# A change to a kernel

A Trainium2 kernel in Tile for eight cores. Each change is traced through the code before it is run; then its result is given, and at the end why.

## The inputs

From the reference program:

~~~python
kernel_name = 'mk_decoder_postln_d1_seqx_r8_56c187'
~~~

The reference program's inputs, by name, type and shape, before any split over the cores:

~~~text
x: bfloat16 [16, 128, 128]
ctx_1024: bfloat16 [16, 128, 128]
L0_attn_W_Q: bfloat16 [16, 64, 128]
L0_attn_b_Q: bfloat16 [16, 64]
L0_attn_W_K: bfloat16 [16, 64, 128]
L0_attn_b_K: bfloat16 [16, 64]
L0_attn_W_V: bfloat16 [16, 64, 128]
L0_attn_b_V: bfloat16 [16, 64]
L0_attn_W_O: bfloat16 [16, 128, 64]
L0_attn_b_O: bfloat16 [128]
L0_xattn_Wq: bfloat16 [1024, 128]
L0_xattn_bq: bfloat16 [1024]
L0_xattn_Wk: bfloat16 [1024, 128]
L0_xattn_bk: bfloat16 [1024]
L0_xattn_Wv: bfloat16 [1024, 128]
L0_xattn_bv: bfloat16 [1024]
L0_xattn_Wo: bfloat16 [128, 1024]
L0_xattn_bo: bfloat16 [128]
L0_ffn_routing_token: bfloat16 [128]
L0_ffn_light_gamma: bfloat16 [128]
L0_ffn_light_w1: bfloat16 [128, 64]
L0_ffn_light_b1: bfloat16 [64]
L0_ffn_light_w2: bfloat16 [64, 128]
L0_ffn_light_b2: bfloat16 [128]
L0_ffn_heavy_gamma: bfloat16 [128]
L0_ffn_heavy_w1: bfloat16 [128, 512]
L0_ffn_heavy_b1: bfloat16 [512]
L0_ffn_heavy_w2: bfloat16 [512, 128]
L0_ffn_heavy_b2: bfloat16 [128]
~~~

## The kernel

This version passes the check below.

~~~python
from concourse import mybir, bass
from concourse.masks import make_identity
BF = mybir.dt.bfloat16
F32 = mybir.dt.float32
I32 = mybir.dt.int32
ACT = mybir.ActivationFunctionType
ALU = mybir.AluOpType
AX = mybir.AxisListType
NB = 2
BIG = 1.0e30
SHIFT = 40.0
LO, HI = 1.0e-30, 1.0e30
CH = ((0, 1, 4, 5), (2, 3, 6, 7))
ORDER = (
    "Qp1 Qp0 Kp1 Ke1 Qe1 RTp Kp0 Qe0 Sp01 CXp CXe Vp0 RTe Ke0 Sp00 Se01 Ve0 WOp Vp1 Se00 Ap01 Ap00 WOe "
    "An01 An00 CSp Ve1 Sp11 XVp0 OTp0 CSe OTe0 Se11 Sp10 XKp1 Yr0 Se10 Ap10 XKe1 XVe0 Ap11 Yp0 An10 An11 "
    "Yst0 XKp0 OTp1 XQb0 OTe1 XVp1 XVd0 Ypow0 X10 XKe0 X1Tp0 Yr1 X1Te0 XSm01 XQp0 XVe1 XQe10 Yp1 XSm00 "
    "XKswap XQe00 XVd1 XSp01 GAp Yst1 Ypow1 XSp00 X11 XQb1 XSe01 GAe X1Tp1 XAp01 X1Te1 XSe00 GAv XQp1 "
    "XSm11 XQe11 XAn01 XAp00 XQe01 XSm10 XAn00 XSp11 XSp10 XOTp0 XWp XSe11 XSe10 XAp11 XWe XOTe0 XAn11 "
    "XAp10 Hb1 XYr0 XYp0 XAn10 XOTp1 GAw XYst0 XOTe1 Hb0 XYr1 XYpow0 XN0 XYp1 XYst1 XYpow1 X20 NTp0 NTe0 "
    "XN1 Hp0 NTp1 X21 TL He0 FYr0 NTe1 Hp1 FLv FYp0 He1 FYr1 FYp1 FYst0 FYst1 FYpow0 Yo0 FLp FYpow1 Yo1 "
    "FLe"
).split()
def input_shard_spec():
    sh = (("core_a", "core_b", "hbm"), None, None)
    return {"x": sh, "ctx_1024": sh}
def kernel(tc, ins, outs):
    nc = tc.nc
    V, S, G, PE = nc.vector, nc.scalar, nc.gpsimd, nc.tensor
    out = outs[0][:, :, :]
    ins = {k: v[tuple([slice(None)] * len(v.shape))] for k, v in ins.items()}
    with tc.sbuf_pool(name="sb", bufs=1) as sb, tc.psum_pool(name="ps", bufs=1) as ps:
        def big(name, dt=F32, shape=(128, 1024)):
            return ps.tile(list(shape), dt, name=name, tag="big", bufs=3)
        def small(name, dt=F32, shape=(128, 512)):
            return ps.tile(list(shape), dt, name=name, tag="sm", bufs=2)
        def cp(eng, o, i):
            if eng is S:
                S.copy(o, i)
            else:
                V.tensor_copy(o, i)
        def tload(name, src, eng, shape=(128, 1024), part=None):
            t = sb.tile(list(shape), BF, name=name)
            eng.dma_start_transpose(out=t[:], in_=src)
            return t
        def load(name, shape, src, eng):
            t = sb.tile(shape, BF, name=name)
            eng.dma_start(out=t[:], in_=src)
            return t
        warm = sb.tile([128, 512], BF, name="warm")
        V.memset(warm[:], 0.0)
        ident = sb.tile([128, 128], BF, name="ident")
        R = sb.tile([128, 128], BF, name="R")
        R2 = sb.tile([128, 128], BF, name="R2")
        w1l = sb.tile([128, 128], BF, name="w1l")
        w2l = sb.tile([128, 128], BF, name="w2l")
        G.memset(R[:], 0.0)
        make_identity(nc, ident[:])
        G.memset(R2[:], 0.0)
        G.memset(w1l[:], 0.0)
        G.memset(w2l[:], 0.0)
        x_sb = load("x_sb", [128, NB, 128], ins["x"].rearrange("b s d -> s b d"), nc.scalar)
        wqT = tload("wqT", ins["L0_attn_W_Q"].rearrange("h k d -> (h k) d"), nc.sync)
        bqT = load("bqT", [128, 8], ins["L0_attn_b_Q"].rearrange("(c i) k -> (i k) c", i=2), nc.scalar)
        wkT = tload("wkT", ins["L0_attn_W_K"].rearrange("h k d -> (h k) d"), nc.sync)
        ctx_sb = load("ctx_sb", [128, NB, 128], ins["ctx_1024"].rearrange("b s d -> s b d"), nc.scalar)
        wvT = tload("wvT", ins["L0_attn_W_V"].rearrange("h k d -> (h k) d"), nc.sync)
        wc = sb.tile([128, 8, 2, 64], BF, name="wc")
        for i in range(2):
            nc.scalar.dma_start(out=wc[:, :, i, :], in_=ins["L0_attn_W_O"][8 * i:8 * i + 8].rearrange("c d k -> d c k"))
        xkwT = tload("xkwT", ins["L0_xattn_Wk"], nc.sync)
        xvwT = tload("xvwT", ins["L0_xattn_Wv"], nc.sync)
        bvb = load("bvb", [128, 1024], ins["L0_xattn_bv"].unsqueeze(0).to_broadcast([128, 1024]), nc.sync)
        xqwT = tload("xqwT", ins["L0_xattn_Wq"], nc.sync)
        xwo_n = load("xwo_n", [128, 1024], ins["L0_xattn_Wo"], nc.sync)
        w1h = load("w1h", [128, 512], ins["L0_ffn_heavy_w1"], nc.sync)
        w2h = load("w2h", [128, 4, 128], ins["L0_ffn_heavy_w2"].rearrange("(c p) d -> p c d", p=128), nc.sync)
        r_xbk, r_xbv, r_xbq, r_bv, r_fin = 0, 16, 32, 40, 48
        r_b1, r_gam = 4, 9
        def row(t, r0, n, src, eng, c1=128):
            eng.dma_start(out=t[r0:r0 + n, 0:c1], in_=src)
        def dup(src):
            return src.rearrange("(h k) -> h k", k=64).unsqueeze(1).to_broadcast([16, 2, 64])
        G.dma_start(out=R[r_bv:r_bv + 8, :].rearrange("c (i k) -> c i k", i=2),
                            in_=ins["L0_attn_b_V"].rearrange("(i c) k -> c i k", i=2))
        row(R, r_fin + 0, 1, ins["L0_attn_b_O"].unsqueeze(0), G)
        G.dma_start(out=R[r_xbk:r_xbk + 16, :].rearrange("h (i k) -> h i k", i=2), in_=dup(ins["L0_xattn_bk"]))
        row(R, r_xbq, 8, ins["L0_xattn_bq"].rearrange("(h k) -> h k", k=128), G)
        row(R, r_fin + 1, 1, ins["L0_xattn_bo"].unsqueeze(0), G)
        row(R2, r_gam + 0, 1, ins["L0_ffn_heavy_gamma"].unsqueeze(0), G)
        row(R2, r_gam + 1, 1, ins["L0_ffn_light_gamma"].unsqueeze(0), G)
        row(R2, r_b1, 4, ins["L0_ffn_heavy_b1"].rearrange("(c p) -> c p", p=128), G)
        row(R2, r_b1 + 4, 1, ins["L0_ffn_light_b1"].unsqueeze(0), G, 64)
        row(R2, 2, 1, ins["L0_ffn_heavy_b2"].unsqueeze(0), G)
        row(R2, 3, 1, ins["L0_ffn_light_b2"].unsqueeze(0), G)
        G.dma_start(out=w1l[:, 0:64], in_=ins["L0_ffn_light_w1"])
        G.dma_start(out=w2l[0:64, :], in_=ins["L0_ffn_light_w2"])
        nshift = sb.tile([128, 1], F32, name="nshift")
        V.memset(nshift[:], -SHIFT)
        mhalf = sb.tile([128, 2], F32, name="mhalf")
        G.memset(mhalf[:], -0.5)
        ones = sb.tile([128, 2], F32, name="ones")
        G.memset(ones[:], 1.0)
        v_sb = sb.tile([128, NB, 16, 66], BF, name="v_sb")
        xv = sb.tile([128, NB, 16, 66], BF, name="xv")
        G.memset(v_sb[:, :, :, 64:66], 1.0)
        G.memset(xv[:, :, :, 64:66], 1.0)
        scr = sb.tile([128, 2], F32, name="scr")
        S.activation(scr[:, 0:1], nshift[:], ACT.Exp)
        mr8 = sb.tile([128, 8], BF, name="mr8")
        V.tensor_scalar(mr8[:], ident[:, 0:8], 1.0, BIG, op0=ALU.subtract, op1=ALU.mult)
        mlt = sb.tile([128, 16, 8], BF, name="mlt")
        V.tensor_copy(mlt[:], ident[:, 0:8].unsqueeze(1).to_broadcast([128, 16, 8]))
        ml = mlt[:].rearrange("p g s -> p (g s)")
        mr = mr8[:].unsqueeze(1).to_broadcast([128, 64, 8])
        rc_all = sb.tile([128, 64], F32, name="rc_all")
        def warmup(n, p=None):
            p = p or small("warm_p")
            for _ in range(n):
                PE.matmul(p[:, 0:512], warm[:, 0:128], warm[:], start=True, stop=True)
        def mm(o, l, r, start=False):
            PE.matmul(o, l, r, start=start, stop=True, skip_group_check=True)
        def rowsel(r):
            return ident[:, r:r + 1].to_broadcast([128, 128])
        warmup(6)
        def transpose2(name, src):
            p = small(name + "_p", BF, (128, 256))
            o = sb.tile([128, 256], BF, name=name)
            for b in range(NB):
                PE.transpose(p[:, b * 128:(b + 1) * 128], src[:, b, :], ident[:])
            V.tensor_copy(o[:], p[:])
            return o
        xT = transpose2("xT", x_sb)
        warmup(2)
        qT = sb.tile([128, 8, 256], BF, name="qT")
        kT = sb.tile([128, 8, 256], BF, name="kT")
        RT = sb.tile([128, 128], BF, name="RT")
        cst = sb.tile([128, 128], BF, name="cst")
        woT = sb.tile([128, 8, 128], BF, name="woT")
        xwoT = sb.tile([128, 8, 128], BF, name="xwoT")
        ctxT = sb.tile([128, 256], BF, name="ctxT")
        xkA = sb.tile([128, 16, 16, 8], BF, name="xkA")
        xkB = sb.tile([128, 16, 16, 8], BF, name="xkB")
        x1 = sb.tile([128, NB, 128], BF, name="x1")
        x2 = sb.tile([128, NB, 128], BF, name="x2")
        xn = sb.tile([128, NB, 128], BF, name="xn")
        y = sb.tile([128, NB, 128], BF, name="y")
        every = sb.tile([128, 8, 256], BF, name="every")
        gam = sb.tile([128, 2], F32, name="gam")
        fl = sb.tile([1, 1], I32, name="fl")
        st = {}
        def tmp(name, shape, dt=BF, bufs=2):
            return sb.tile(shape, dt, name=name, tag=name, bufs=bufs)
        def once(key, name, shape):
            if key not in st:
                st[key] = tmp(name, shape)
            return st[key]
        def flat(t):
            return t.rearrange("p a b -> p (a b)")
        def transpose8(dst, srcs):
            for c in range(8):
                PE.transpose(dst[:, c * 128:(c + 1) * 128], srcs(c), ident[:])
        def Qp(g, wT=None):
            p = st["Q", g] = big("q_p")
            for j, c in enumerate(CH[g]):
                mm(p[:, j * 256:(j + 1) * 256], (wT or wqT)[:, c * 128:(c + 1) * 128], xT[:], start=(j % 2 == 0))
        def split(o, p, g):
            return (o[:].rearrange("p (x g y) t -> p g x y t", x=2, g=2)[:, g],
                    p[:].rearrange("p (x y t) -> p x y t", x=2, y=2))
        def Qe(g):
            dst, src = split(qT, st["Q", g], g)
            bias = bqT[:].rearrange("p (x g y) -> p g x y", x=2, g=2)[:, g]
            for x in range(2):
                V.tensor_tensor(dst[:, x], src[:, x], bias[:, x].unsqueeze(2).to_broadcast([128, 2, 256]), op=ALU.add)
        def Kp(g):
            p = st["K", g] = big("k_p")
            for j, c in enumerate(CH[g]):
                mm(p[:, j * 256:(j + 1) * 256], wkT[:, c * 128:(c + 1) * 128], xT[:], start=(j % 2 == 0))
        def Ke(g):
            dst, src = split(kT, st["K", g], g)
            for x in range(2):
                S.copy(dst[:, x], src[:, x])
        def Vp(b):
            p = st["V", b] = big("v_p")
            for j in range(2):
                mm(p[:, j * 512:(j + 1) * 512], xT[:, b * 128:(b + 1) * 128], wvT[:, j * 512:(j + 1) * 512], start=True)
        def Ve(b):
            cp((V, S)[b], v_sb[:, b, :, 0:64], st["V", b][:].rearrange("p (h k) -> p h k", k=64))
        def sa_op(t, b, u, c):
            return t[64 * u:64 * u + 64, c, b * 128:(b + 1) * 128]
        def Sp(b, g, safe=False):
            p = st["S", b, g] = big("sa_s")
            for w in range(4):
                for u in range(2):
                    c = CH[g][w]
                    mm(p[:, u * 512 + w * 128:u * 512 + (w + 1) * 128], sa_op(kT, b, u, c), sa_op(qT, b, u, c), start=(w == 0))
            if safe:
                for r in range(8):
                    mm(p[:, r * 128:(r + 1) * 128], rowsel(g * 8 + r), st["mT", b][:])
        def expo(p, dst, safe):
            if safe:
                S.activation(dst, p, ACT.Exp, scale=0.125)
            else:
                S.activation(dst, p, ACT.Exp, scale=0.125, bias=nshift[:])
        def Se(b, g, safe=False):
            expo(st["S", b, g][:], once(("pT", b), "sa_pT", [128, 2, 2, 512])[:, g].rearrange("p u t -> p (u t)"), safe)
        def Ap(b, g):
            p = st["A", b, g] = big("sa_o")
            for u in range(2):
                for w in range(4):
                    mm(p[:, u * 512 + w * 66:u * 512 + w * 66 + 65], st["pT", b][:, g, u, w * 128:(w + 1) * 128],
                       v_sb[:, b, 2 * CH[g][w] + u, 0:65], start=(w == 0))
        def normalise(p, dst, rc):
            pv = p[:].rearrange("p (u f) -> p u f", u=2)[:, :, 0:264].rearrange("p u (w k) -> p u w k", k=66)
            V.reciprocal(rc.rearrange("p (u w) -> p u w", u=2), pv[:, :, :, 64])
            for u in range(2):
                V.tensor_tensor(dst[:, u], pv[:, u, :, 0:64].rearrange("p (i y) k -> p i y k", i=2),
                                rc[:, u * 4:u * 4 + 4].rearrange("p (i y) -> p i y", i=2).unsqueeze(3).to_broadcast([128, 2, 2, 64]),
                                op=ALU.mult)
        def An(b, g):
            on = once(("on", b), "sa_on", [128, 8, 2, 64])
            normalise(st["A", b, g], on[:].rearrange("p (g y u) i k -> p g u i y k", g=2, u=2)[:, g],
                      rc_all[:, 16 * b + 8 * g:16 * b + 8 * g + 8])
        def OTp(b):
            p = st["OT", b] = small("oT_p", BF, (128, 1024))
            on = st["on", b][:].rearrange("p c i k -> p c (i k)")
            transpose8(p, lambda c: on[:, c])
        def OTe(b):
            st["oT", b] = tmp("oT", [128, 8, 128])
            V.tensor_copy(flat(st["oT", b][:]), st["OT", b][:])
        def oproj(p, oT, w):
            for c in range(8):
                mm(p[:], oT[:, c, :], w[:, c, :])
        def Yr(b):
            p = st["y", b] = small("sa_y", F32, (128, 128))
            mm(p[:], xT[:, b * 128:(b + 1) * 128], ident[:], start=True)
            mm(p[:], ident[:], cst[:])
        def Yp(b):
            oproj(st["y", b], st["oT", b], woT)
        def stats(b):
            p = st["y", b]
            s6 = tmp("ln_st", [128, 6], F32, 4)
            V.bn_stats(s6[:], p[:])
            mv = st["mv", b] = tmp("ln_mv", [128, 2], F32, 4)
            V.bn_aggr(mv[:], s6[:])
            vv = st["vv", b] = tmp("ln_v", [128, 2], F32, 4)
            V.tensor_scalar_add(vv[:, 0:1], mv[:, 1:2], 1e-5)
        def rsqrt(b, n):
            vv = st["vv", b]
            G.tensor_tensor(vv[:, 0:n], vv[:, 0:n], mhalf[:, 0:n], op=ALU.pow)
        def centred(b, dst, j):
            V.tensor_scalar(dst[:, b, :], st["y", b][:], st["mv", b][:, 0:1], st["vv", b][:, j:j + 1],
                            op0=ALU.subtract, op1=ALU.mult)
        Yst, Ypow = stats, lambda b: rsqrt(b, 1)
        def X1(b):
            centred(b, x1, 0)
        def RTp():
            p = st["RT"] = small("RT_p", BF, (128, 128))
            PE.transpose(p[:], R[:], ident[:])
        def RTe():
            V.tensor_copy(RT[:], st["RT"][:])
        def WOp():
            p = st["WO"] = small("wo_p", BF, (128, 1024))
            transpose8(p, lambda c: wc[:, c].rearrange("d i k -> d (i k)"))
        def WOe():
            V.tensor_copy(flat(woT[:]), st["WO"][:])
        def CSp():
            p = st["CS"] = small("cst_p", F32, (128, 128))
            mm(p[:], rowsel(r_fin), R[:], start=True)
            for c in range(8):
                mm(p[:], RT[:, r_bv + c:r_bv + c + 1].to_broadcast([128, 128]), woT[:, c, :])
        def CSe():
            V.tensor_copy(cst[:], st["CS"][:])
        def CXp():
            p = st["CX"] = small("ctx_p", BF, (128, 256))
            for b in range(NB):
                PE.transpose(p[:, b * 128:(b + 1) * 128], ctx_sb[:, b, :], ident[:])
        def CXe():
            V.tensor_copy(ctxT[:], st["CX"][:])
        def XWp():
            p = st["XW"] = small("xwo_p", BF, (128, 1024))
            transpose8(p, lambda c: xwo_n[:, c * 128:(c + 1) * 128])
        def XWe():
            S.copy(flat(xwoT[:]), st["XW"][:])
        def XKp(g):
            p = st["XK", g] = big("px")
            for j in range(2):
                h0 = g * 8 + j * 4
                mm(p[:, j * 512:(j + 1) * 512], R[:],
                   ident[:, r_xbk + h0:r_xbk + h0 + 4].unsqueeze(2).to_broadcast([128, 4, 128]), start=True)
            for j in range(8):
                for b in range(NB):
                    mm(p[64 * b:64 * b + 64, j * 128:(j + 1) * 128], xkwT[:, (g * 8 + j) * 64:(g * 8 + j + 1) * 64],
                       ctxT[:, b * 128:(b + 1) * 128])
        def XKe(g):
            S.copy(xkA[:, :, g * 8:(g + 1) * 8, :], st["XK", g][:].rearrange("p (h s i) -> p i h s", h=8, s=8))
        def XKswap():
            nc.sync.dma_start(out=xkB[0:64], in_=xkA[64:128])
            nc.sync.dma_start(out=xkB[64:128], in_=xkA[0:64])
        def xkop(b, hh, si):
            t = xkA if hh == b else xkB
            return t[64 * hh:64 * hh + 64, si].rearrange("p h s -> p (h s)")
        def XVp(b):
            p = st["XV", b] = big("xv_p")
            for j in range(2):
                mm(p[:, j * 512:(j + 1) * 512], ctxT[:, b * 128:(b + 1) * 128], xvwT[:, j * 512:(j + 1) * 512], start=True)
        def XVe(b):
            vx = st["vx", b] = sb.tile([128, 16, 64], BF, name="vx%d" % b)
            for j in range(2):
                c = slice(j * 512, (j + 1) * 512)
                V.tensor_tensor(flat(vx[:])[:, c], st["XV", b][:, c], bvb[:, c], op=ALU.add)
        def XVd(b):
            dv = nc.dram_tensor("dv%d" % b, [16, 128, 64], BF)[:, :, :]
            nc.sync.dma_start(out=dv.rearrange("g t k -> t g k"), in_=st["vx", b][:])
            nc.sync.dma_start(out=xv[:, b, :, 0:64], in_=dv.rearrange("g (s i) k -> (g s) i k", s=8))
        def X1Tp(b):
            p = st["X1T", b] = small("x1T_p", BF, (128, 128))
            PE.transpose(p[:], x1[:, b, :], ident[:])
        def X1Te(b):
            st["x1T", b] = tmp("x1T", [128, 128])
            V.tensor_copy(st["x1T", b][:], st["X1T", b][:])
        def XQb(b):
            p = st["XQ", b] = big("xq_p")
            for j in range(2):
                mm(p[:, j * 512:(j + 1) * 512], R[:],
                   ident[:, r_xbq + 4 * j:r_xbq + 4 * j + 4].unsqueeze(2).to_broadcast([128, 4, 128]), start=True)
        def XQp(b):
            for h in range(8):
                mm(st["XQ", b][:, h * 128:(h + 1) * 128], xqwT[:, h * 128:(h + 1) * 128], st["x1T", b][:])
        def XQe0(b):
            once(("xq", b), "xq", [128, 16, 8, 8])
            cp(V, st["xq", b][:, :, 0:4, :], st["XQ", b][:, 0:512].rearrange("p (h s i) -> p i h s", h=4, s=8))
        def XQe1(b):
            once(("xq", b), "xq", [128, 16, 8, 8])
            cp(S, st["xq", b][:, :, 4:8, :], st["XQ", b][:, 512:1024].rearrange("p (h s i) -> p i h s", h=4, s=8))
        def xqop(b, hh, si):
            return st["xq", b][64 * hh:64 * hh + 64, si].rearrange("p h s -> p (h s)")
        def XSm(b, g):
            p = st["XS", b, g] = big("xa_s")
            for hh in range(2):
                mm(p[:, hh * 512:(hh + 1) * 512], ml, mr, start=True)
        def XSp(b, g, safe=False):
            p = st["XS", b, g]
            for w in range(8):
                for hh in range(2):
                    mm(p[:, hh * 512 + w * 64:hh * 512 + (w + 1) * 64], xkop(b, hh, g * 8 + w), xqop(b, hh, g * 8 + w))
            if safe:
                for w in range(8):
                    for hh in range(2):
                        mm(p[:, hh * 512 + w * 64:hh * 512 + (w + 1) * 64], rowsel(g * 8 + w),
                           st["mT", b][:, 64 * hh:64 * hh + 64])
        def XSe(b, g, safe=False):
            once(("xpT", b), "xa_pT", [128, 2, 8, 8, 2, 8])
            expo(st["XS", b, g][:].rearrange("p (u x s) -> p u x s", u=2, s=8),
                 st["xpT", b][:, g].rearrange("p i h u s -> p u (i h) s"), safe)
        def XAp(b, g):
            p = st["XA", b, g] = big("xa_o")
            for w in range(8):
                c0 = (w // 4) * 512 + (w % 4) * 66
                mm(p[:, c0:c0 + 65], st["xpT", b][:, g, w].rearrange("p h u s -> p (h u s)"),
                   xv[:, b, g * 8 + w, 0:65], start=(w % 4 == 0))
        def XAn(b, g):
            on = once(("xon", b), "xa_on", [128, 8, 2, 64])
            normalise(st["XA", b, g], on[:].rearrange("p (g u i) y k -> p g u i y k", g=2, u=2)[:, g],
                      rc_all[:, 32 + 16 * b + 8 * g:32 + 16 * b + 8 * g + 8])
        def XOTp(b):
            p = st["OT", b] = small("oT_p", BF, (128, 1024))
            on = st["xon", b][:].rearrange("p c i k -> p c (i k)")
            transpose8(p, lambda c: on[:, c])
        XOTe = OTe
        def XYr(b):
            p = st["y", b] = small("xa_y", F32, (128, 128))
            mm(p[:], ident[:], x1[:, b, :], start=True)
            mm(p[:], rowsel(r_fin + 1), R[:])
        def XYp(b):
            oproj(st["y", b], st["oT", b], xwoT)
        def XYst(b):
            stats(b)
            vv = st["vv", b]
            V.tensor_scalar(vv[:, 1:2], vv[:, 0:1], 1e-24 / 128.0, st["mv", b][:, 1:2], op0=ALU.mult, op1=ALU.max)
        def XYpow(b):
            rsqrt(b, 2)
        def XN(b):
            centred(b, xn, 1)
        def X2(b):
            centred(b, x2, 0)
        def NTp(b):
            p = st["NT", b] = small("xnT_p", BF, (128, 128))
            PE.transpose(p[:], xn[:, b, :], ident[:])
        def NTe(b):
            st["xnT", b] = tmp("xnT", [128, 128])
            V.tensor_copy(st["xnT", b][:], st["NT", b][:])
        def Hb(b):
            p = st["H", b] = big("ff_h")
            mm(p[:, 0:512], R2[:], ident[:, r_b1:r_b1 + 4].unsqueeze(2).to_broadcast([128, 4, 128]), start=True)
            mm(p[:, 512:640], R2[:], ident[:, r_b1 + 4:r_b1 + 5].to_broadcast([128, 128]), start=True)
        def Hp(b):
            p = st["H", b]
            for c in range(4):
                mm(p[:, c * 128:(c + 1) * 128], w1h[:, c * 128:(c + 1) * 128], st["xnT", b][:])
            mm(p[:, 512:640], w1l[:], st["xnT", b][:])
        def He(b):
            st["hh", b] = tmp("hh", [128, 5, 128])
            S.activation(flat(st["hh", b][:]), st["H", b][:, 0:640], ACT.Gelu)
        def FYr(b):
            p = st["y", b] = small("ff_y", F32, (128, 128))
            mm(p[:], ident[:], x2[:, b, :], start=True)
            for r in (2, 3):
                mm(p[:], rowsel(r), R2[:])
        def FYp(b):
            p, hh = st["y", b], st["hh", b]
            for c in range(4):
                mm(p[:], hh[:, c, :], w2h[:, c, :])
            mm(p[:], hh[:, 4, :], w2l[:])
        FYst, FYpow = stats, lambda b: rsqrt(b, 1)
        def Yo(b):
            centred(b, y, 0)
        def GAv():
            V.tensor_copy(every[:, 0, 0:2], R2[:, 0:2])
        def GAp():
            p = st["GA"] = small("gp", BF, (128, 128))
            PE.transpose(p[:], R2[:], ident[:])
        def GAe():
            V.tensor_copy(gam[:], st["GA"][:, r_gam:r_gam + 2])
        def GAw():
            G.tensor_scalar_mul(w1h[:], w1h[:], gam[:, 0:1])
            G.tensor_scalar_mul(w1l[:], w1l[:], gam[:, 1:2])
        def FLv():
            cl = st["cl"] = sb.tile([128, 64], F32, name="cl")
            V.tensor_scalar(cl[:], rc_all[:], LO, HI, op0=ALU.max, op1=ALU.min)
            V.tensor_tensor(cl[:], cl[:], rc_all[:], op=ALU.not_equal)
        def FLp():
            p = st["FL"] = small("flp", F32, (1, 64))
            PE.matmul(p[:], ones[:, 0:1], st["cl"][:], start=True, stop=True)
        def FLe():
            fls = sb.tile([1, 1], F32, name="fls")
            V.tensor_reduce(out=fls[:], in_=st["FL"][:], axis=AX.X, op=ALU.add)
            V.tensor_copy(fl[:], fls[:])
        steps = {k: f for k, f in locals().items() if callable(f)}
        def step(name):
            k = len(name)
            while name[:k] not in steps:
                k -= 1
            steps[name[:k]](*(int(c) for c in name[k:]))
        E = mybir.EngineType
        with tc.manual_schedule(engines={E.PE, E.Activation, E.DVE, E.Pool}):
            for name in ORDER:
                if name != "TL":
                    step(name)
        def transposed_max(b, nm):
            mp = small("mp", BF, (128, 128))
            PE.transpose(mp[:], nm[:], ident[:])
            st["mT", b] = tmp("mT", [128, 128])
            V.tensor_copy(st["mT", b][:], mp[:])
        def sa_max(b):
            nm = tmp("nm", [128, 128])
            V.memset(nm[:], 0.0)
            for g in range(2):
                p = big("sa_n")
                for w in range(4):
                    for u in range(2):
                        c = CH[g][w]
                        mm(p[:, u * 512 + w * 128:u * 512 + (w + 1) * 128], sa_op(qT, b, u, c), sa_op(kT, b, u, c), start=(w == 0))
                V.tensor_reduce(out=nm[:, g * 8:g * 8 + 8], in_=p[:].rearrange("p (a t) -> p a t", t=128),
                                axis=AX.X, op=ALU.max, negate=True)
            transposed_max(b, nm)
        def xa_max(b):
            nm = tmp("nm", [128, 128])
            V.memset(nm[:], 0.0)
            for q4 in range(4):
                p = big("xa_n")
                for hh in range(2):
                    mm(p[:, hh * 512:(hh + 1) * 512], ml, mr, start=True)
                    for w in range(4):
                        mm(p[64 * hh:64 * hh + 64, hh * 512 + w * 128:hh * 512 + (w + 1) * 128],
                           xqop(b, hh, q4 * 4 + w), xkop(b, hh, q4 * 4 + w))
                for hh in range(2):
                    pr = slice(64 * hh, 64 * hh + 64)
                    V.tensor_reduce(out=nm[pr, q4 * 4:q4 * 4 + 4],
                                    in_=p[pr, hh * 512:(hh + 1) * 512].rearrange("p (a t) -> p a t", t=128),
                                    axis=AX.X, op=ALU.max, negate=True)
            transposed_max(b, nm)
        bad = nc.values_load(fl[0:1, 0:1], min_val=0, max_val=128 * 64)
        with tc.If(bad > 0):
            for b in range(NB):
                for k in ("pT", "on", "xq", "xpT", "xon"):
                    st.pop((k, b))
                sa_max(b)
                for g in range(2):
                    Sp(b, g, True)
                    Se(b, g, True)
                for g in range(2):
                    Ap(b, g)
                    An(b, g)
                for f in (OTp, OTe, Yr, Yp, Yst, Ypow, X1, X1Tp, X1Te, XQb, XQp, XQe0, XQe1):
                    f(b)
                xa_max(b)
                for g in range(2):
                    XSm(b, g)
                    XSp(b, g, True)
                    XSe(b, g, True)
                for g in range(2):
                    XAp(b, g)
                    XAn(b, g)
                for f in (XOTp, XOTe, XYr, XYp, XYst, XYpow, XN, X2, NTp, NTe, Hb, Hp, He, FYr, FYp, FYst, FYpow, Yo):
                    f(b)
        with tc.collective(replica_groups=[list(range(8))], shared_outs=[every[:]], sems=1) as cc:
            (recv,) = cc.sems
            cc.remote_dma_broadcast_einops(every[:], y[:].rearrange("p b d -> p (b d)"), remote_sem=recv,
                                           repeat="R p f -> S p R f")
            cc.wait_inc(recv, 16, acquire=[every[:]])
        nc.sync.dma_start(out=out.rearrange("(r b) s d -> s (r b) d", r=8),
                          in_=every[:].rearrange("p r (b d) -> p (r b) d", d=128))
~~~

## The check

Each version is built for the chip and then run in the instruction-level simulator with its race detector on. The run must end, and the outputs must be finite and agree with the reference within bounds. A version can fail by a data race, a semaphore race, a deadlock, NaN or inf, wrong values, a read of memory that it has not written, or a refusal by the build. The simulator fills memory that was never written with NaN and refuses most reads of bytes that still belong to an earlier tile. Tile gives a tile its slot at its first write; tiles of one tag take their slots in the order in which the code first writes them, while other ready work may be reordered; a deadlock over slots is found when the kernel is built.

## Change 1, to the kernel above

~~~diff
--- before.py
+++ after.py
@@ -12,14 +12,13 @@
 LO, HI = 1.0e-30, 1.0e30
 CH = ((0, 1, 4, 5), (2, 3, 6, 7))
 ORDER = (
-    "Qp1 Qp0 Kp1 Ke1 Qe1 RTp Kp0 Qe0 Sp01 CXp CXe Vp0 RTe Ke0 Sp00 Se01 Ve0 WOp Vp1 Se00 Ap01 Ap00 WOe "
-    "An01 An00 CSp Ve1 Sp11 XVp0 OTp0 CSe OTe0 Se11 Sp10 XKp1 Yr0 Se10 Ap10 XKe1 XVe0 Ap11 Yp0 An10 An11 "
-    "Yst0 XKp0 OTp1 XQb0 OTe1 XVp1 XVd0 Ypow0 X10 XKe0 X1Tp0 Yr1 X1Te0 XSm01 XQp0 XVe1 XQe10 Yp1 XSm00 "
-    "XKswap XQe00 XVd1 XSp01 GAp Yst1 Ypow1 XSp00 X11 XQb1 XSe01 GAe X1Tp1 XAp01 X1Te1 XSe00 GAv XQp1 "
-    "XSm11 XQe11 XAn01 XAp00 XQe01 XSm10 XAn00 XSp11 XSp10 XOTp0 XWp XSe11 XSe10 XAp11 XWe XOTe0 XAn11 "
-    "XAp10 Hb1 XYr0 XYp0 XAn10 XOTp1 GAw XYst0 XOTe1 Hb0 XYr1 XYpow0 XN0 XYp1 XYst1 XYpow1 X20 NTp0 NTe0 "
-    "XN1 Hp0 NTp1 X21 TL He0 FYr0 NTe1 Hp1 FLv FYp0 He1 FYr1 FYp1 FYst0 FYst1 FYpow0 Yo0 FLp FYpow1 Yo1 "
-    "FLe"
+    "Qp0 Qp1 Qe0 Qe1 Kp0 Kp1 Ke0 WOp Sp00 Vp0 WOe Ke1 Vp1 Se00 Sp01 Ve1 Ve0 CXp Se01 RTp Ap00 RTe An00 "
+    "Sp11 CXe CSp Se11 Ap01 Sp10 CSe Yr0 An01 XVp0 Se10 GAv OTp0 Ap10 XVe0 OTe0 XKp1 An10 Yp0 Ap11 Yst0 "
+    "XKe1 An11 XKp0 XKe0 Ypow0 X10 XVp1 OTp1 X1Tp0 XQb0 X1Te0 OTe1 Yr1 XQp0 Yp1 GAp XVe1 GAe XVw0 Yst1 "
+    "XKswap Ypow1 XSm00 XQe10 XQe00 X11 XWp XSm01 XKs XSp00 X1Tp1 XQb1 X1Te1 XQp1 XVd0 XVw1 XQe01 XSp01 "
+    "XWe XSe00 XQe11 XAp00 XSe01 XSm11 XSp11 XAp01 XAn00 XSm10 XVd1 XSp10 GAw XAn01 XSe11 XAp11 XOTp0 "
+    "XSe10 XYr0 XAn11 XOTe0 XAp10 XAn10 XYp0 XOTp1 TL XYst0 XOTe1 XYr1 XYpow0 XYp1 XN0 X20 NTp0 Hb0 XYst1 "
+    "XYpow1 NTe0 Hp0 Hb1 He0 FYa XN1 FYr0 X21 NTp1 FYr1 NTe1 Hp1 FLv He1 FYp0 FYp1 FYst FLp FYpow FLe Yo"
 ).split()
 def input_shard_spec():
     sh = (("core_a", "core_b", "hbm"), None, None)
@@ -103,8 +102,10 @@
         G.memset(ones[:], 1.0)
         v_sb = sb.tile([128, NB, 16, 66], BF, name="v_sb")
         xv = sb.tile([128, NB, 16, 66], BF, name="xv")
+        vx = sb.tile([128, NB, 16, 66], BF, name="vx")
+        selb = sb.tile([128, 128], BF, name="selb")
         G.memset(v_sb[:, :, :, 64:66], 1.0)
-        G.memset(xv[:, :, :, 64:66], 1.0)
+        G.memset(vx[:, :, :, 64:66], 1.0)
         scr = sb.tile([128, 2], F32, name="scr")
         S.activation(scr[:, 0:1], nshift[:], ACT.Exp)
         mr8 = sb.tile([128, 8], BF, name="mr8")
@@ -113,6 +114,7 @@
         V.tensor_copy(mlt[:], ident[:, 0:8].unsqueeze(1).to_broadcast([128, 16, 8]))
         ml = mlt[:].rearrange("p g s -> p (g s)")
         mr = mr8[:].unsqueeze(1).to_broadcast([128, 64, 8])
+        V.tensor_tensor(selb[:], ident[:, 2:3].to_broadcast([128, 128]), ident[:, 3:4].to_broadcast([128, 128]), op=ALU.add)
         rc_all = sb.tile([128, 64], F32, name="rc_all")
         def warmup(n, p=None):
             p = p or small("warm_p")
@@ -131,7 +133,7 @@
             V.tensor_copy(o[:], p[:])
             return o
         xT = transpose2("xT", x_sb)
-        warmup(2)
+        warmup(1)
         qT = sb.tile([128, 8, 256], BF, name="qT")
         kT = sb.tile([128, 8, 256], BF, name="kT")
         RT = sb.tile([128, 128], BF, name="RT")
@@ -144,7 +146,7 @@
         x1 = sb.tile([128, NB, 128], BF, name="x1")
         x2 = sb.tile([128, NB, 128], BF, name="x2")
         xn = sb.tile([128, NB, 128], BF, name="xn")
-        y = sb.tile([128, NB, 128], BF, name="y")
+        y = sb.tile([128, 2, 128], BF, name="y")
         every = sb.tile([128, 8, 256], BF, name="every")
         gam = sb.tile([128, 2], F32, name="gam")
         fl = sb.tile([1, 1], I32, name="fl")
@@ -294,8 +296,9 @@
                        ctxT[:, b * 128:(b + 1) * 128])
         def XKe(g):
             S.copy(xkA[:, :, g * 8:(g + 1) * 8, :], st["XK", g][:].rearrange("p (h s i) -> p i h s", h=8, s=8))
+        def XKs():
+            nc.sync.dma_start(out=xkB[0:64], in_=xkA[64:128])
         def XKswap():
-            nc.sync.dma_start(out=xkB[0:64], in_=xkA[64:128])
             nc.sync.dma_start(out=xkB[64:128], in_=xkA[0:64])
         def xkop(b, hh, si):
             t = xkA if hh == b else xkB
@@ -305,14 +308,16 @@
             for j in range(2):
                 mm(p[:, j * 512:(j + 1) * 512], ctxT[:, b * 128:(b + 1) * 128], xvwT[:, j * 512:(j + 1) * 512], start=True)
         def XVe(b):
-            vx = st["vx", b] = sb.tile([128, 16, 64], BF, name="vx%d" % b)
             for j in range(2):
                 c = slice(j * 512, (j + 1) * 512)
-                V.tensor_tensor(flat(vx[:])[:, c], st["XV", b][:, c], bvb[:, c], op=ALU.add)
+                V.tensor_tensor(vx[:, b, 8 * j:8 * j + 8, 0:64], st["XV", b][:, c].rearrange("p (g k) -> p g k", k=64),
+                                bvb[:, c].rearrange("p (g k) -> p g k", k=64), op=ALU.add)
+        def XVw(b):
+            st["dv", b] = nc.dram_tensor("dv%d" % b, [16, 128, 66], BF)[:, :, :]
+            nc.sync.dma_start(out=st["dv", b].rearrange("g t k -> t g k"), in_=vx[:, b])
         def XVd(b):
-            dv = nc.dram_tensor("dv%d" % b, [16, 128, 64], BF)[:, :, :]
-            nc.sync.dma_start(out=dv.rearrange("g t k -> t g k"), in_=st["vx", b][:])
-            nc.sync.dma_start(out=xv[:, b, :, 0:64], in_=dv.rearrange("g (s i) k -> (g s) i k", s=8))
+            nc.sync.dma_start(out=xv[:, b].rearrange("p i k -> p (i k)"),
+                              in_=st["dv", b].rearrange("g (s i) k -> (g s) (i k)", s=8))
         def X1Tp(b):
             p = st["X1T", b] = small("x1T_p", BF, (128, 128))
             PE.transpose(p[:], x1[:, b, :], ident[:])
@@ -402,19 +407,35 @@
         def He(b):
             st["hh", b] = tmp("hh", [128, 5, 128])
             S.activation(flat(st["hh", b][:]), st["H", b][:, 0:640], ACT.Gelu)
+        def FYa():
+            st["fy"] = small("ff_y", F32, (128, 2, 128))
+            mm(st["fy"][:], selb[:], R2[:].unsqueeze(1).to_broadcast([128, 2, 128]), start=True)
         def FYr(b):
-            p = st["y", b] = small("ff_y", F32, (128, 128))
-            mm(p[:], ident[:], x2[:, b, :], start=True)
-            for r in (2, 3):
-                mm(p[:], rowsel(r), R2[:])
+            for j in range(2):
+                mm(st["fy"][64 * b:64 * b + 64, j, :], ident[:, j::2], x2[:, b, :])
         def FYp(b):
-            p, hh = st["y", b], st["hh", b]
-            for c in range(4):
-                mm(p[:], hh[:, c, :], w2h[:, c, :])
-            mm(p[:], hh[:, 4, :], w2l[:])
-        FYst, FYpow = stats, lambda b: rsqrt(b, 1)
-        def Yo(b):
-            centred(b, y, 0)
+            hh = st["hh", b]
+            for j in range(2):
+                p = st["fy"][64 * b:64 * b + 64, j, :]
+                for c in range(4):
+                    mm(p, hh[:, c, j::2], w2h[:, c, :])
+                mm(p, hh[:, 4, j::2], w2l[:])
+        def FYst():
+            p = st["fy"]
+            s6 = tmp("fl_st", [128, 2, 6], F32)
+            mv = st["fmv"] = tmp("fl_mv", [128, 2, 2], F32)
+            vv = st["fvv"] = tmp("fl_v", [128, 2], F32)
+            for j in range(2):
+                V.bn_stats(s6[:, j, :], p[:, j, :])
+            for j in range(2):
+                V.bn_aggr(mv[:, j, :], s6[:, j, :])
+            V.tensor_scalar_add(vv[:], mv[:, :, 1], 1e-5)
+        def FYpow():
+            G.tensor_tensor(st["fvv"][:], st["fvv"][:], mhalf[:], op=ALU.pow)
+        def Yo():
+            for j in range(2):
+                V.tensor_scalar(y[:, j, :], st["fy"][:, j, :], st["fmv"][:, j, 0:1], st["fvv"][:, j:j + 1],
+                                op0=ALU.subtract, op1=ALU.mult)
         def GAv():
             V.tensor_copy(every[:, 0, 0:2], R2[:, 0:2])
         def GAp():
@@ -443,7 +464,7 @@
                 k -= 1
             steps[name[:k]](*(int(c) for c in name[k:]))
         E = mybir.EngineType
-        with tc.manual_schedule(engines={E.PE, E.Activation, E.DVE, E.Pool}):
+        with tc.manual_schedule(engines={E.PE, E.Activation, E.DVE, E.Pool, E.SP}):
             for name in ORDER:
                 if name != "TL":
                     step(name)
@@ -502,12 +523,13 @@
                 for g in range(2):
                     XAp(b, g)
                     XAn(b, g)
-                for f in (XOTp, XOTe, XYr, XYp, XYst, XYpow, XN, X2, NTp, NTe, Hb, Hp, He, FYr, FYp, FYst, FYpow, Yo):
+                for f in (XOTp, XOTe, XYr, XYp, XYst, XYpow, XN, X2, NTp, NTe, Hb, Hp, He):
                     f(b)
+            for f in (FYa, lambda: FYr(0), lambda: FYp(0), lambda: FYr(1), lambda: FYp(1), FYst, FYpow, Yo):
+                f()
         with tc.collective(replica_groups=[list(range(8))], shared_outs=[every[:]], sems=1) as cc:
             (recv,) = cc.sems
-            cc.remote_dma_broadcast_einops(every[:], y[:].rearrange("p b d -> p (b d)"), remote_sem=recv,
+            cc.remote_dma_broadcast_einops(every[:], flat(y[:]), remote_sem=recv,
                                            repeat="R p f -> S p R f")
             cc.wait_inc(recv, 16, acquire=[every[:]])
-        nc.sync.dma_start(out=out.rearrange("(r b) s d -> s (r b) d", r=8),
-                          in_=every[:].rearrange("p r (b d) -> p (r b) d", d=128))
+        nc.sync.dma_start(out=out.rearrange("(r b) (s j) d -> (b s) r (j d)", r=8, j=2), in_=every[:])
~~~

### Trace

1. The diff, hunk by hunk.
 - `ORDER` is rewritten; it drives PSUM tags `big` (3 slots of 2 banks) and `sm` (2 slots of 1 bank).
 - `vx` becomes one [128,2,16,66] tile; its columns 64:66 get the memset that `xv` had. `selb` [128,128] is new.
 - `selb` is computed on VectorE; `warmup(2)` becomes `warmup(1)`; `y` keeps its shape under a new meaning.
 - `XKs` is split from `XKswap`; `XVd` is split into `XVw` and `XVd`, with 66-wide DRAM rows.
 - The last layer uses one PSUM tile `fy` [128,2,128] through `FYa, FYr, FYp, FYst, FYpow, Yo`.
 - SP joins `manual_schedule`; the fallback tail, the broadcast source and the output DMA change.

2. Can `big` deadlock? Live tiles are counted at each first write; an earlier release must free a slot.
 - Qp0 1, Qp1 2, Qe0/Qe1 to 0; Kp0 1, Kp1 2, Ke0 to 1; Sp00 2, Vp0 3, Ke1 to 2, Vp1 3, Se00 to 2, Sp01 3, Ve1/Ve0 to 1, Se01 to 0.
 - Ap00 1, An00 0, Sp11 1, Se11 0, Ap01 1, Sp10 2, An01 1, XVp0 2, Se10 1, Ap10 2, XVe0 1, XKp1 2, An10 1, Ap11 2, XKe1 1, An11 0, XKp0 1, XKe0 0.
 - XVp1 1, XQb0 2, XVe1 1, XSm00 2, XQe10 and XQe00 to 1, XSm01 2, XQb1 3, XSe00 after XQe01 to 2, XQe11 to 1, XAp00 2, XSe01 1, XSm11 2, XAp01 3, XAn00 2, XSm10 3.
 - XAn01 2, XSe11 1, XAp11 2, XSe10 1, XAn11 0, XAp10 1, XAn10 0, Hb0 1, Hb1 2, He0 1, He1 0.
 The count never exceeds 3, so each first write finds a slot released by an earlier step.

3. Can `sm` deadlock? WOp 1, WOe 0; CXp 1, RTp 2, RTe 1, CXe 0; CSp 1, CSe 0; Yr0 1, OTp0 2, OTe0 1, X10 0; OTp1 1, X1Tp0 2, X1Te0 1, OTe1 0.
 Yr1 1, GAp 2, GAe 1, X11 0; XWp 1, X1Tp1 2, X1Te1 1, XWe 0; XOTp0 1, XYr0 2, XOTe0 1, XOTp1 2, XOTe1 1, XYr1 2.
 X20 releases y0: 1; NTp0 2, NTe0 1, FYa 2, X21 1, NTp1 2, NTe1 1, FLp 2, FLe 1, Yo 0. One of the tightest points is FYa beside y1, and it is 2.

4. Does any step read before its producer in the new order?
 - Sp00 needs chunks `CH[0]`, from Qe0 and Ke0; Sp01 and Sp11 follow Ke1. Ap00 follows Se00 and Ve0. CSp follows RTe and WOe; Yr0 follows CSe.
 - XKp1 follows CXe; XKswap follows XKe0 and XKe1; XSp00 reads `xkB[64:128]` after XKswap. XSp10 and XSp11 read `xkB[0:64]`, written by XKs earlier.
 - XAp00 follows XSe00 and XVd0; XAp11 follows XVd1 and XSe11. XOTp0 follows XAn00 and XAn01; XOTp1 follows XAn11 and XAn10.
 - GAw follows GAe and precedes Hp0. FLv follows all eight `normalise` calls, so `rc_all` is full. FLe precedes `values_load`.
 Every listed read has its writer earlier.

5. Do the names resolve? "XKs" matches `XKs`; "XKswap" matches whole. "XQe10" finds `XQe1` with 0. "FYst", "FYpow", "FYa", "Yo" leave no digits, matching functions of no argument. "X20" finds `X2`.

6. SP now runs in printed order: XVw0, XKswap, XKs, XVd0, XVw1, XVd1. Could one wait on something behind it? XVw0 needs XVe0, the swaps need XKe0/XKe1, XVd0 needs XVw0, and XVw1 needs XVe1. All these producers lie earlier. No later compute step is needed by an earlier SP entry, so no cycle arises.

7. The DRAM trip. XVw writes `vx[:, b]`, [128,16,66], to `g t k -> t g k`. XVd reads partition (g s): g stride 128·66 = 8448, s stride 16·66 = 1056, and 8·1056 = 8448, so they merge. Free size is 1056, equal to `xv[:, b]` flattened.
 Is XVd ordered after XVw? The Trainium skill's DMA page says one queue does not order dependent DMAs; a completion wait is needed. Both go through the same `st["dv", b]` tensor, so Tile tracks the write then the read and emits the wait. Splitting the function does not change tensor or ranges.

8. Is `xv` column 64 written? `vx[..., 64:66]` is memset to 1.0, XVe fills 0:64 (j=0 groups 0–7, j=1 groups 8–15), and XVw carries all 66. `XAp` reads 0:65. All bytes are defined.

9. `selb`: column 2 of `ident` plus column 3, each broadcast, gives ones in rows 2 and 3, zeros elsewhere. Both inputs start at partition 0 in SBUF. As `lhsT`, it yields R2[2]+R2[3] on every output row, the two b2 biases; this equals the two former `rowsel` matmuls.

10. Accumulation in `fy`. FYa writes [128,2,128] fp32, 1 KiB in one bank, with `start=True` on all four quadrants. Then FYr and FYp write partitions 64b..64b+63, column block j, without start. The PSUM page says the bits are held per quadrant × column, and a matmul without the first flag adds where set. FYa set all 256 columns on all quadrants, and no later start touches this bank: FLp gets another slot. So every term adds.
 b=0,j=0 writes rows 0–63; b=1,j=1 writes rows 64–127, columns 128–255. The output offset 64 is a legal column tile.

11. Row mapping. `ident[:, j::2]` is 64 columns j, j+2, …, so output row m holds token 2m+j of x2. `hh[:, c, j::2]` selects the same tokens. Thus partition 64b+s, block j, is token 2s+j of batch b.
 The output view `(r b) (s j) d -> (b s) r (j d)` has b stride 16384, s stride 256, 64·256 = 16384; they merge. r stride is 32768 and (j d) is 256 contiguous. It matches `every` [128,8,256].

12. Statistics. `bn_stats` reads 128 values for each j into six; `bn_aggr` fills mv; `mv[:, :, 1]` gives both variances, and vv [128,2] goes through Pool `pow` with `mhalf` [128,2], all in SBUF. Yo takes mean `fmv[:, j, 0:1]` and factor `fvv[:, j:j+1]`. Pool touches no PSUM.

13. Does the fallback still rebuild everything? Both batches reach He, leaving `hh` 0 and 1 in two slots and x2 full. The tail then allocates a fresh `fy`, performs FYa before any addition, and Yo rewrites `y`. The first pass's `fy` is free after its Yo.

14. Neighbours at the tail. PE writes FLp into another bank while VectorE reads `fy`; DVE order is FYst, FLe, Yo, and Pool's FYpow sits between by data dependence only. `flat(y[:])` is [128,256], as the broadcast expects. SBUF growth is under 1 KiB.

15. The counts close, the layouts agree end to end, and no unwritten read appears. The riskiest new access is the partition-split accumulation into `fy`, closed by FYa's `start=True` over `st["fy"][:]`. Remaining doubt lies in the builder's handling of SP in the manual schedule. The forecast is a pass.

Verdict before the run: it passes the check (chance of passing: 88 in 100).

### Result

The version passed the check.

## Why change 1 passed

A near version read memory that it had not written, or went out of bounds:

~~~text
concourse.bass_interp.WorkerFailure: Worker process crashed during simulation: 1 (exit code 1), 2 (exit code 1), 3 (exit code 1), 4 (exit code 1), 5 (exit code 1), 6 (exit code 1), 7 (exit code 1), 8 (exit code 1)
Worker 1 raised RuntimeError: Attempt to read data for sbuf tensor xkB_199 (id: 46) accessed memory that's uninitialized
(The other workers' errors are in this exception's `raised`, and on stderr.)
~~~

From that version to this one:

~~~diff
--- before.py
+++ after.py
@@ -13,11 +13,11 @@
 CH = ((0, 1, 4, 5), (2, 3, 6, 7))
 ORDER = (
-    "Qp0 Kp0 Qp1 RTp Qe0 Kp1 Qe1 Ke0 Ke1 Sp00 CXp RTe Vp0 CXe Sp01 Se00 Ve0 WOp Vp1 Se01 Ve1 Ap00 WOe "
-    "An00 Ap01 An01 CSp Sp11 CSe XVp0 Se11 OTp0 XVe0 Sp10 Ap11 Se10 Yr0 XKp0 OTe0 Ap10 Yp0 An11 An10 Yst0 "
-    "Ypow0 XKp1 GAv OTp1 X10 XKe0 XVp1 XKe1 X1Tp0 OTe1 XVw0 XQb0 X1Te0 XKswap Yr1 XWp Yp1 XVe1 XQp0 Yst1 "
-    "Ypow1 XSm01 XQe00 XQb1 XVd0 X11 XQe10 XSp01 XWe XVw1 X1Tp1 XSm00 X1Te1 XQp1 XSe01 XQe11 XSp00 XAp01 "
-    "XQe01 XSm11 GAp XSe00 XAn01 XSp11 XVd1 XAp00 XSm10 XSe11 GAe XSp10 XAp11 XSe10 XAn00 TL XYr0 XOTp0 "
-    "XAp10 Hb0 XAn11 GAw XOTe0 XAn10 XYp0 XOTp1 XYst0 XYpow0 XOTe1 XYr1 XN0 XYp1 X20 XYst1 XYpow1 Hb1 "
-    "NTp0 NTe0 Hp0 FYa FYr0 XN1 X21 NTp1 XKs He0 FYr1 NTe1 Hp1 He1 FYp0 FYp1 FLv FYst FYpow FLp FLe Yo"
+    "Qp0 Qp1 Qe0 Qe1 Kp0 Kp1 Ke0 WOp Sp00 Vp0 WOe Ke1 Vp1 Se00 Sp01 Ve1 Ve0 CXp Se01 RTp Ap00 RTe An00 "
+    "Sp11 CXe CSp Se11 Ap01 Sp10 CSe Yr0 An01 XVp0 Se10 GAv OTp0 Ap10 XVe0 OTe0 XKp1 An10 Yp0 Ap11 Yst0 "
+    "XKe1 An11 XKp0 XKe0 Ypow0 X10 XVp1 OTp1 X1Tp0 XQb0 X1Te0 OTe1 Yr1 XQp0 Yp1 GAp XVe1 GAe XVw0 Yst1 "
+    "XKswap Ypow1 XSm00 XQe10 XQe00 X11 XWp XSm01 XKs XSp00 X1Tp1 XQb1 X1Te1 XQp1 XVd0 XVw1 XQe01 XSp01 "
+    "XWe XSe00 XQe11 XAp00 XSe01 XSm11 XSp11 XAp01 XAn00 XSm10 XVd1 XSp10 GAw XAn01 XSe11 XAp11 XOTp0 "
+    "XSe10 XYr0 XAn11 XOTe0 XAp10 XAn10 XYp0 XOTp1 TL XYst0 XOTe1 XYr1 XYpow0 XYp1 XN0 X20 NTp0 Hb0 XYst1 "
+    "XYpow1 NTe0 Hp0 Hb1 He0 FYa XN1 FYr0 X21 NTp1 FYr1 NTe1 Hp1 FLv He1 FYp0 FYp1 FYst FLp FYpow FLe Yo"
 ).split()
 def input_shard_spec():
~~~

The near version broke at the split of the key swap. `xkop` takes `xkB` whenever `hh` differs from `b`. For b = 0 it reads `xkB[64:128]`, which `XKswap` writes. For b = 1 it reads `xkB[0:64]`, which after the change only `XKs` writes, through `nc.sync.dma_start(out=xkB[0:64], in_=xkA[64:128])`.

The passing `ORDER` has `XSm01 XKs XSp00`, with `XSp11` and `XSp10` both later, so the write is traced before either read and Tile can make the read wait for it.

The near version's `ORDER` has `X21 NTp1 XKs He0`, after both `XSp11` and `XSp10`. Those reads then have no earlier writer to wait for. Its message names `xkB_199` as uninitialized; the reader is likely `XSp11`, the first of the two in that order, since the message names no instruction. The shown diff alters only `ORDER`.

The rule for matmul operands such as these, from the check's text and the message, is that bytes read must already have a write to their own tile, not only an earlier tile's; here the code order supplies it. Before the change one `XKswap` wrote both halves, placed ahead of every `XSp`.

On a chip. No chip run of this version is shown, and a pass in the simulator leaves that open.

The trace in hindsight. The forecast was right. Step 4 decided it: "XSp10 and XSp11 read `xkB[0:64]`, written by XKs earlier" holds in the passing order and fails in the near one, which differs in many other places too but failed on this tile. Step 15 ranked the `fy` accumulation as the riskiest access, while the near run failed at `xkB`. The open doubt there, "the builder's handling of SP in the manual schedule", was a guess about the builder; the pass settles that this order builds and runs in the simulator. The `If` arm of step 13 is not shown to have run.

To carry over. When a step that writes both halves of a tile is split and a hand-written order is changed, list which half each reader takes and check that its own writer stands earlier in the order.
